# A change to a kernel

A Trainium2 kernel in raw Bass. Each change is traced through the code before it is run; then its result is given, and at the end why.

## The inputs

The reference program's inputs, by name, type and shape:

~~~text
x: float32 [4, 512, 512]
fside_BxSx1_0: float32 [4, 512, 1]
cond_2048: float32 [4, 512]
L1_cond_ada_w: float32 [512, 3072]
L1_cond_ada_b: float32 [3072]
L1_cond_qkv_w: float32 [512, 6144]
L1_cond_qkv_b: float32 [6144]
L1_cond_out_w: float32 [2048, 512]
L1_cond_out_b: float32 [512]
L1_cond_ffn_w1: float32 [512, 2048]
L1_cond_ffn_b1: float32 [2048]
L1_cond_ffn_w2: float32 [2048, 512]
L1_cond_ffn_b2: float32 [512]
~~~

## The kernel

This version passes the check below. Parts that the changes do not touch are left out, as marked.

~~~python
from contextlib import ExitStack
import numpy as np
import concourse.bass as bass
from concourse import mybir
F32 = mybir.dt.float32
F32R = mybir.dt.float32r
I32 = mybir.dt.int32
U16 = mybir.dt.uint16
BF16 = mybir.dt.bfloat16
F16 = mybir.dt.float16
ALU = mybir.AluOpType
ACT = mybir.ActivationFunctionType
AX = mybir.AxisListType
P = 128
B, T, D = 4, 512, 512
H, DH = 16, 128
F = 2048
# ... lines 18 to 20 left out
C = D // P
NT = T // P
KC = F // P
HALF = 1024
QUAD = 4
NHALF = 48
# ... lines 27 to 34 left out
ROWS = (slice(0, T // 2), slice(T // 2, T))
Y_PIECES = C + 1
LNS = 3
BANKS = {"out": (7, 4, 5, 6, 7), "mlp_out": (4, 5, 6, 7), "mlp_in": (4, 5, 6, 7, 0, 1, 2, 4, 5, 0, 1, 6, 7, 2, 0, 1)}
def mlp_in_users(bank, before=KC):
    return 1 + max((f for f in range(before) if BANKS["mlp_in"][f] == bank), default=-1)
# ... lines 41 to 47 left out
for _name, _n in (("bq", H), ("bk", H), ("bv", H), ("ob", C), ("b1", KC), ("b2", C),
                  ("ada_b", 6 * C), ("s", B * NT), ("cond", C * B)):
# ... lines 50 to 52 left out
def bisection_slots():
    places = [("out", u, r) for u in range(1, 4) for r in range(4)][2:-4]
    places += [("mlp_in", u, r) for u in range(4) for r in range(4) if (u or r == 3) and (u < 3 or r)]
    places += [("mlp_out", u, r) for u in range(4) for r in range(4)]
    del places[LEVEL - HEAD_STEPS]
    return {place: HEAD_STEPS + n for n, place in enumerate(places[:STEPS - HEAD_STEPS])}
SLOTS = bisection_slots()
OUT_TILES = NT
BACK_LAST = 7
OUT_HALVES = 6
RANK_SLOT = ("mlp_out", 1, 1)
LN1_SLOT = ("mlp_out", 3, 2)
ADA_STEP = 8
FAR = float(1 << 20)
UNIT = float(2.0 ** -(LEVEL + 1))
HOLD = 7
def places():
    place = {}
# ... lines 71 to 75 left out
    for unit in range(NUNIT):
        for j in range(2):
            place[unit_half(unit, j)] = (unit % 2, j)
# ... lines 79 to 87 left out
def unit_half(unit, j):
    return 22 + j if unit == 0 else NQKV + 2 * unit + j
def rows_half(n):
    at = n - unit_half(8, 0)
# ... lines 92 to 101 left out
PRE = tuple([v_half(1, 0), v_half(1, 1)] + [unit_half(u, j) for u in (6, 7, 8, 9) for j in range(2)])
EARLY = 4
ORDER = [n for n in range(EARLY)] + list(PRE) + [n for n in range(EARLY, NHALF) if n not in PRE]
AT = {n: k for k, n in enumerate(ORDER)}
AHEAD = EARLY + len(PRE)
# ... lines 107 to 110 left out
def mlp_place(n):
    return ("mlp_in", n // 4, n % 4) if n < KC else ("mlp_out", 0, n - KC)
# ... lines 113 to 118 left out
def is_first(b):
    return isinstance(b, int) and b == 0
def block_kernel(nc, x, cond, weights, ada_w, cols, out):
    ctx = ExitStack()
    with ctx:
# ... lines 124 to 159 left out
        gate_row = at("gate_row", [P, 2, D], F32, v_at)
        z = at("z", [P, NT, D], F32, v_at + 8192)
        x2 = at("x2", [P, NT, D], F32, v_at + 16384)
# ... lines 163 to 173 left out
        before = new("before", [P, P], F16)
        ada = new("ada", [P, 6 * C, B], F32)
        ada1 = new("ada1", [P, 2 * C], F32)
        ada2 = new("ada2", [P, 4 * C], F32)
# ... lines 178 to 209 left out
        gate_rows = nc.dram_tensor("gate_rows", (B * 2 * C, P), F32, kind="Internal").ap()
        by_rows = weights[unit_half(8, 0):unit_half(8, 0) + 8].rearrange("(u j) p n -> j p u n", j=2)
        bank = [ctx.enter_context(nc.psum_tensor(f"bank{i}", [P, 512], F32)) for i in range(8)]
# ... lines 213 to 232 left out
        zt_done, xt_full, xt_hi, xt_lo = sem("zt_done"), sem("xt_full"), sem("xt_hi"), sem("xt_lo")
        xt_lo0, xm_first = sem("xt_lo0"), sem("xm_first")
        f_done, g_done, h_hi, h_lo = sem("f_done"), sem("g_done"), sem("h_hi"), sem("h_lo")
        gates_turned, gates_copied = sem("gates_turned"), sem("gates_copied")
        y2_half, y2_tile, gated_ready, rows_saved, row_in = (sem("y2_half"), sem("y2_tile"), sem("gated_ready"),
# ... lines 238 to 247 left out
        y_added, y2_added = sem("y_added"), sem("y2_added")
        out_stored = sem("out_stored")
        waits_met = sem("waits_met")
        STORE_CREDIT = 16
# ... lines 252 to 256 left out
        def wait_apart(eng, signal, value):
            eng.wait_ge(signal, value)
            eng.sem_inc(waits_met, 1)
        desk_saved = [sem(f"desk_saved{i}") for i in range(DESKS)]
        def desk(k):
            turn = (k - EARLY) % DESKS
# ... lines 263 to 272 left out
        def w_wait(eng, b, n):
            if is_first(b) and n in PRE:
                eng.wait_ge(w_in[PLACE[n]], 16 * (w_credit(PLACE[n]) + before_in_place(n, PRE) + 1))
            elif is_first(b):
                eng.wait_ge(w_ready, AT[n] + 1)
            else:
                eng.wait_ge(w_in[PLACE[n]], b * (16 * USES[PLACE[n]]) + 16 * (TURN[n] + 1))
        @block.sync
        def _(sp):
            def save_split(k):
                n = ORDER[k]
                sp.wait_ge(w_ready, k + 1)
                if n in PRE:
# ... lines 286 to 292 stand in the diff
                    by = rows_half(ORDER[k])
                    if by is None:
                        sp.dma_start(wraw[:, k % 2, :], weights[ORDER[k]]).then_inc(raw_in[k % 2], 16)
                    else:
# ... lines 297 to 303 stand in the diff
                sp.wait_ge(w_saved[PLACE[n]], 16 * before_in_place(n, ORDER[:EARLY] + ORDER[AHEAD:]))
                sp.dma_start(w_place(n), scratch[n]).then_inc(w_in[PLACE[n]], 16)
            def load_split(b, n, freed, count):
                wait_apart(sp, freed, count)
                sp.dma_start(w_place(n), scratch[n]).then_inc(w_in[PLACE[n]], 16)
# ... lines 309 to 314 left out
            def load_qk(b, h):
                if h >= 2:
                    load_split(b, qk_half(h), k_done, b * H + (h - 1))
                else:
                    load_split(b, qk_half(h), y2_tile, b * OUT_TILES)
            def load_unit_half(b, u, half):
                n = unit_half(u, half)
                if u == 0:
                    load_split(b, n, v_done, b * H + H)
                elif u == 1:
                    load_split(b, n, k_done, b * H + (H - 1 + half))
                elif u in (2, 3) and half == 0:
                    load_split(b, n, pv_done, b * H + (H - 1 + u - 2))
                elif u < 6:
                    load_split(b, n, y_done, b * Y_PIECES + (u - 1 if u < 5 else Y_PIECES))
                elif u < 10:
                    load_split(b, n, f_done, b * KC + 4 * (u - 5))
# ... lines 332 to 336 left out
            def load_x(b):
                sp.dma_start(rank, seq(x_seq, b)).then_inc(xn_in, 16)
                row = cond[b:b + 1, :] if isinstance(b, int) else cond[bass.ds(b, 1), :]
                sp.dma_start(tb[:, :], row.to_broadcast([P, T])).then_inc(tb_in, 16)
            def load_x_again(b):
                sp.dma_start(xr[:, :, :].rearrange("p i d -> p (i d)"), seq(x_seq, b)).then_inc(xr_in, 16)
            def store(b):
                wait_apart(sp, y2_added, (b + 1) * OUT_TILES)
                sp.dma_start(seq(out_seq, b), x2[:, :, :].rearrange("p i d -> p (i d)"))\
                    .then_inc(out_stored, 16)
            def store_tile(t):
                wait_apart(sp, y2_added, (B - 1) * OUT_TILES + t + 1)
                sp.dma_start(out[B - 1].rearrange("(p i) d -> p i d", p=P)[:, t, :], x2[:, t, :])\
                    .then_inc(out_stored, 16)
            def save_gate_rows():
                wait_apart(sp, gates_copied, 1)
                sp.dma_start(gate_rows, gate_t[:, :]).then_inc(rows_saved, 16)
            def load_gate_row(b):
                wait_apart(sp, y_added, b + 1)
                rows = gate_rows.rearrange("(b k) p -> b (k p)", b=B)
                sp.dma_start(gate_row[:, :, :].rearrange("p k d -> p (k d)"), rows[b:b + 1].to_broadcast([P, 2 * D]))\
                    .then_inc(row_in, 16)
            def first_sequence():
                load_raw(2, AHEAD + 2)
                for k in range(EARLY):
                    save_split(k)
                wait_apart(sp, xm_ready, 1)
                load_x(1)
                save_gate_rows()
                for i in range(DESKS):
                    sp.wait_ge(desk_saved[i], 16 * len(range(i, len(PRE), DESKS)))
                for n in PRE:
                    if n in (v_half(1, 0), v_half(1, 1)):
                        load_ahead(n, v_done, QUAD)
                load_raw(AHEAD + 2, AT[unit_half(3, 0)])
                wait_apart(sp, pt_done, H * NT)
                load_x_again(1)
# ... lines 374 to 380 stand in the diff
                load_gate_row(0)
                load_raw(AT[unit_half(10, 0)] + 2, NHALF)
                save_split(NHALF - 2)
                save_split(NHALF - 1)
                for place in PLACES:
                    sp.wait_ge(w_saved[place], 16 * w_credit(place))
            def sequence(b, last=False):
# ... lines 388 to 391 left out
                if not last:
                    wait_apart(sp, xm_ready, b + 1)
# ... lines 394 to 403 left out
                if not last:
                    wait_apart(sp, pt_done, b * (H * NT) + H * NT)
# ... lines 406 to 414 left out
            sp.sem_inc(out_stored, STORE_CREDIT)
            for place in PLACES:
                sp.sem_inc(w_in[place], 16 * w_credit(place))
            for i in range(NT):
                sp.dma_start(rank[:, i * T:(i + 1) * T], x_seq[0][:, i * T:(i + 1) * T]).then_inc(x0_in[i], 16)
            sp.wait_ge(x0_in[NT - 1], 16)
            load_raw(0, 2)
            for c in range(C):
                sp.dma_start(adaw[:, c, :], ada_w[c * P:(c + 1) * P, :]).then_inc(ada_in, 16)
            load_x_again(0)
            first_sequence()
            for b in range(1, B - 1):
                sequence(b)
            sequence(B - 1, last=True)
            for t in range(OUT_TILES):
                store_tile(t)
            sp.wait_ge(out_stored, 16 * (B - 1 + OUT_TILES) + STORE_CREDIT)
        @block.gpsimd
        def _(pool):
            minus_inf = pool.to_reg(float("-inf"))
            nc.gpsimd.memset(ident[:, :], 0.0).then_inc(ident_zero, 1)
            nc.gpsimd.memset(ones[:, :], 1.0).then_inc(ident_zero, 1)
            nc.gpsimd.memset(minus_half[:, :], -0.5).then_inc(consts_ready, 1)
            nc.gpsimd.memset(big[:, :], BIG).then_inc(consts_ready, 1)
            nc.gpsimd.memset(minus_half_big[:, :], -BIG / 2).then_inc(consts_ready, 1)
# ... lines 440 to 454 left out
            def split_lo(k):
                region, half = PLACE[ORDER[k]]
                span = slice(half * HALF, (half + 1) * HALF)
# ... lines 458 to 461 left out
            def split_early(k):
                region, half = PLACE[ORDER[k]]
# ... lines 464 to 467 left out
            def first_rows_lo(b):
                for c in range(C):
                    pool.wait_ge(xt_full, (b * LNS + 2) * C + (c + 1))
                    pool.wait_ge(xt_hi, (b * LNS + 2) * C + (c + 1))
                    nc.gpsimd.tensor_tensor(xT[:, 1, c, ROWS[0]], tmp[:, c, ROWS[0]],
                                            xT[:, 0, c, ROWS[0]].bitcast(F32), ALU.subtract).then_inc(xt_lo0, 1)
            def scale_low():
                nc.gpsimd.tensor_scalar(low[:, :], keys16[:, :, 0], UNIT, None, ALU.mult).then_inc(low_scaled, 1)
            def split_on_desk(k):
                if k == HOLD:
                    wait_apart(pool, cand_ready, LEVEL + 1)
                turn = (k - EARLY) // DESKS
                if turn:
                    pool.wait_ge(desk_saved[(k - EARLY) % DESKS], 16 * turn)
# ... lines 482 to 486 left out
            def finish_modulation():
# ... lines 488 to 490 left out
                nc.gpsimd.tensor_tensor(ada[:, :, :], ada[:, :, :],
                                        ada_b.unsqueeze(2).to_broadcast([P, 6 * C, B]), ALU.add)
                pool.drain()
                for part in (1, 4):
                    nc.gpsimd.tensor_scalar(ada[:, part * C:(part + 1) * C, :], ada[:, part * C:(part + 1) * C, :],
                                            1.0, None, ALU.add)
                pool.drain()
                nc.gpsimd.tensor_copy(ada1[:, :], ada[:, 0:2 * C, 0]).then_inc(ada_ready, 1)
# ... lines 499 to 501 left out
                nc.gpsimd.tensor_tensor(gates[:, :, 1, :], gate2, b2.unsqueeze(1).to_broadcast([P, B, C]), ALU.mult)\
                    .then_inc(gated_ready, 1)
            def first_sequence():
                for k in range(AHEAD, NHALF):
                    if ORDER[k] == qk_half(4):
# ... lines 507 to 512 stand in the diff
            scale_low()
            for k in range(EARLY):
                split_early(k)
            for k in range(EARLY, AHEAD):
                split_on_desk(k)
            finish_modulation()
            first_sequence()
            for b in range(1, B):
                if b < B - 1:
                    clear_diagonal(b + 1, *range(NT))
                first_rows_lo(b)
        @block.scalar
        def _(act_e):
# ... lines 526 to 544 left out
                nc.scalar.mul(far_cand[:, :], cand[:, :], -FAR / unit(t, LEVEL)).then_inc(far_ready, 1)
                act_e.wait_ge(far_ready, t * 2 + 1)
                act_e.wait_ge(ties_counted, t + 1)
                nc.scalar.activation(low[:, :], low[:, :], ACT.Identity, bias=far_cand[:, :], scale=FAR / unit(t, LEVEL))\
                    .then_inc(far_ready, 1)
            def ln_root(k, lo=0, hi=NT):
# ... lines 551 to 558 stand in the diff
                    nc.scalar.activation(tmp[:, c, rows], bank[c][:, rows], ACT.Identity,
                                         bias=shift[:, c:c + 1], scale=scale1[:, c:c + 1]).then_inc(xt_full, 1)
            def split_hi(b, n, freed, count):
                if not is_first(b) or AT[n] < AHEAD:
                    return
                region, half = PLACE[n]
                act_e.wait_ge(freed, count)
                k = AT[n]
                if TURN[n]:
                    act_e.wait_ge(w_saved[PLACE[n]], 16 * before_in_place(n, ORDER[:EARLY] + ORDER[AHEAD:]))
# ... lines 569 to 577 left out
            def split_qk(b, h):
                if h >= 2:
                    split_hi(b, qk_half(h), k_done, b * H + (h - 1))
                else:
                    split_hi(b, qk_half(h), y2_tile, b * OUT_TILES)
            def split_unit(b, u, *halves_of_it):
                for half in halves_of_it or (0, 1):
                    n = unit_half(u, half)
                    if u == 0:
                        split_hi(b, n, v_done, b * H + H)
                    elif u == 1:
                        split_hi(b, n, k_done, b * H + H)
                    elif u < 6:
                        split_hi(b, n, y_done, b * Y_PIECES + (u - 1 if u < 5 else Y_PIECES))
                    elif u < 10:
                        split_hi(b, n, f_done, b * KC + 4 * (u - 5))
                    else:
                        split_hi(b, n, y2_half, b * OUT_HALVES + (2 * (u - 10) + half + 1))
            def v_part(b, idx):
                act_e.wait_ge(v_done, b * H + (idx + 1))
                if b and idx == 0:
                    act_e.wait_ge(y2_added, b * OUT_TILES)
                if idx == QUAD:
                    act_e.wait_ge(out_stored, b * 16 + STORE_CREDIT)
                bk = bank[4 + idx] if idx < 4 else bank[7]
                nc.scalar.copy(v[:, (idx // 4) % 2, 0, idx % 4, :], bk[:, :]).then_inc(v_hi, 1)
            def qk_part(b, h):
# ... lines 605 to 609 left out
                nc.scalar.activation(qk[:, 1, 0, :], bank[5 if h else 2][:, :], ACT.Identity,
                                     bias=col("bk", h))\
# ... lines 612 to 639 left out
            def refill(b, h, half):
                if h in (3, 7):
                    split_v(b, h // QUAD + 2, half)
                elif h == 11:
                    split_unit(b, 0, half)
            def sequence(b, last=False):
# ... lines 646 to 664 left out
                next_count(("out", 1, 3))
                split_unit(b, 2, 1)
                for r in range(4):
                    if r % 2 == 0:
                        split_unit(b, 3, r // 2)
# ... lines 670 to 678 stand in the diff
                    next_count(mlp_place(n))
                    f = n - GELU_LAG
                    if f < 0:
                        continue
                    act_e.wait_ge(f_done, b * KC + (f + 1))
                    if f >= 4:
                        act_e.wait_ge(h_lo, b * KC + (f - 3))
                    bk = bank[BANKS["mlp_in"][f]]
                    nc.scalar.activation(tmp[:, f % 4, :], bk[:, :], ACT.Gelu,
                                         bias=col("b1", f)).then_inc(g_done, 1)
                    nc.scalar.activation(act[:, 0, f, :], bk[:, :], ACT.Gelu,
# ... lines 690 to 692 left out
                    elif f % 4 == 1 and f > 4:
                        split_unit(b, 5 + f // 4, 1)
                for u in range(4):
                    for r in range(4):
# ... lines 697 to 700 left out
                        if 4 * u + r >= GELU_LAG:
                            next_count(("mlp_out", u, r))
                        if (u, r) == (0, 2):
                            split_unit(b, 10, 0)
                        elif (u, r) == (1, 2):
                            split_unit(b, 11, 0)
                        elif (u, r) == (2, 0):
                            split_unit(b, 11, 1)
                            if not last:
                                ln_root(b * LNS + LNS + 1)
                        elif not last and (u, r) in ((2, 3), (3, 1)):
                            split_v(b + 1, 0, u - 2)
                if not last:
                    ln_hi(b * LNS + LNS + 1, ada1[:, 0:C], ada1[:, C:2 * C])
# ... lines 715 to 723 left out
            act_e.wait_ge(ada_done, 1)
            nc.scalar.copy(ada[:, :, :].rearrange("p m b -> p (m b)"), bank[0][:, 0:6 * C * B]).then_inc(ada_raw, 1)
            ln_root(0, 0, NT // 2)
            act_e.wait_ge(ada_ready, 1)
            act_e.wait_ge(gates_turned, 1)
# ... lines 729 to 736 stand in the diff
                sequence(b)
            sequence(B - 1, last=True)
        @block.vector
        def _(dve):
            V = nc.vector
            def count(t, step):
                end = count_split(t)
                src = keys16[:, :end, 1] if step < LEVEL else low[:, :end]
                with nc.allow_low_precision(reason=EXACT):
                    V.tensor_scalar(passed_v[:, :end], src, cand[:, :], None, op0=ALU.is_ge, op1=ALU.add,
                                    accum_out=cnt_v[:, :]).then_inc(counted_v, 1)
                if is_t0(t):
                    far = TOP_BIT / (1 << step % LEVEL) / 2 * unit(t, step)
                    V.tensor_scalar(bounds[:, 0:1], cand[:, :], -far, None, ALU.add)
                    V.tensor_scalar(bounds[:, 1:2], cand[:, :], far, None, ALU.add)
# ... lines 752 to 756 left out
            def topk_rowmax(t):
# ... lines 758 to 765 left out
                src = small[:, COLS["s"][0]:COLS["s"][1]].rearrange("p (b i) -> p b i", b=B)
                V.tensor_scalar(scur[:, :], src[:, t, :], float(np.float32(T ** -0.5)), None, ALU.mult)
            def topk_adj(t, lo, hi):
                dve.wait_ge(xexp_done, t * NT + hi)
                V.reciprocal(rinv[:, lo:hi], nxsum[:, lo:hi])
                dve.drain()
                V.tensor_tensor(factor[:, lo:hi], rinv[:, lo:hi], scur[:, lo:hi], ALU.mult)
                dve.drain()
                dve.wait_ge(tb_in, t * 16 + 16)
                for i in range(lo, hi):
                    V.scalar_tensor_tensor(adj[:, i, :], tb[:, :], factor[:, i:i + 1], adj[:, i, :],
                                           ALU.mult, ALU.mult).then_inc(adj_ready, 1)
                dve.drain()
            def topk_keys(t, lo, hi):
                for i in range(lo, hi):
# ... lines 781 to 790 left out
            def topk_move(t, step):
# ... lines 792 to 796 left out
                else:
                    V.tensor_scalar(step_up[:, :], total(step)[:, 0:1], float(KTOP - P * NCOUNT // 2) - 0.5, bit,
                                    ALU.is_gt, ALU.mult)
                    dve.drain()
                    move = V.tensor_scalar(cand[:, :], cand[:, :], step_up[:, :], -bit / 2, ALU.add, ALU.add)
# ... lines 802 to 841 left out
            def normalise(k, src, parts, lo=0, hi=NT):
                take_moments(lo, hi, parts)
                scale_rows(k, src, lo, hi)
            def take_moments(lo, hi, parts):
                dve.drain()
                for i in range(lo, hi):
                    ins = V.bn_aggr(meanvar[:, i, :], stats[:, i, 0:parts, :].rearrange("p a s -> p (a s)"))
                ins.then_inc(var_ready, 1)
                dve.drain()
                for i in range(lo, hi):
                    V.tensor_scalar(var[:, i:i + 1], meanvar[:, i, 1:2], EPS, None, ALU.add)
                dve.drain()
            def scale_rows(k, src, lo, hi):
                dve.wait_ge(std_ready, k + 1)
                V.reciprocal(rstd[:, lo:hi], std[:, lo:hi])
                dve.drain()
                V.tensor_tensor(newt[:, lo:hi], rstd[:, lo:hi], rstd[:, lo:hi], ALU.mult)
                dve.drain()
                V.scalar_tensor_tensor(newt[:, lo:hi], newt[:, lo:hi], -0.5, var[:, lo:hi], ALU.mult, ALU.mult)
                dve.drain()
                V.scalar_tensor_tensor(rstd[:, lo:hi], newt[:, lo:hi], 1.5, rstd[:, lo:hi], ALU.add, ALU.mult)
                dve.drain()
                for i in range(lo, hi):
                    V.tensor_scalar(z[:, i, :], src[:, i, :], meanvar[:, i, 0:1], rstd[:, i:i + 1],
                                    ALU.subtract, ALU.mult).then_inc(z_ready, 1)
            def modulate_lo(k, rows=slice(0, T), done=xt_lo):
                for c in range(C):
                    dve.wait_ge(xt_full, k * C + (c + 1))
                    dve.wait_ge(xt_hi, k * C + (c + 1))
                    V.tensor_tensor(xT[:, 1, c, rows], tmp[:, c, rows], xT[:, 0, c, rows].bitcast(F32),
                                    ALU.subtract).then_inc(done, 1)
            def v_part(b, idx):
                dve.wait_ge(v_hi, b * H + (idx + 1))
                bk = bank[4 + idx] if idx < 4 else bank[7]
# ... lines 876 to 879 left out
            def qk_part(b, h):
# ... lines 881 to 883 left out
                biased_lo(qk[:, 1, 1, :], bank[5 if h else 2][:, :], col("bk", h), qk[:, 1, 0, :]).then_inc(k_lo, 1)
            def topk_under_head(t, h):
                if h == 0:
                    topk_rowmax(t)
                elif h == 1:
                    topk_adj(t, 0, 2)
                elif h == 2:
                    topk_adj(t, 2, NT)
                    topk_keys(t, 0, 1)
                elif h == 3:
                    topk_keys(t, 1, 3)
                elif h == 4:
                    topk_keys(t, 3, NT)
                    start_level(t, 0)
                elif h >= FIRST_TOTAL:
                    count(t, h + 1 - FIRST_TOTAL)
            def head(b, h, last):
                tile = h * NT
                for i in range(NT + 1):
# ... lines 903 to 909 left out
                    if i < NT:
                        V.tensor_scalar(nbias[:, i:i + 1], rowmax[:, i:i + 1], -SCALE, None, ALU.mult)\
                            .then_inc(nbias_ready, 1)
                    if i:
                        V.tensor_scalar(prob[:, i - 1, :], prob[:, i - 1, :], rinv[:, i - 1:i], None, ALU.mult)\
# ... lines 915 to 929 left out
            def gate(gated, u, bias, gates, bk, rows=slice(0, T)):
                V.tensor_scalar(yT[:, u, rows], bk[:, rows], col(bias, u), gates[:, u:u + 1],
                                ALU.add, ALU.mult).then_inc(gated, 1)
            def hidden_lo(b, f):
                dve.wait_ge(h_hi, b * KC + (f + 1))
                V.tensor_tensor(act[:, 1, f, :], tmp[:, f % 4, :], act[:, 0, f, :].bitcast(F32),
                                ALU.subtract).then_inc(h_lo, 1)
            def sequence(b, last=False):
                src = ada[:, 2 * C:6 * C, b] if isinstance(b, int) else \
                    ada[:, 2 * C:6 * C, bass.ds(b, 1)].rearrange("p c a -> p (c a)")
                V.tensor_copy(ada2[:, :], src)
# ... lines 941 to 945 left out
                    head(b, h, last)
                def step_at(place):
                    if not last and place in SLOTS:
                        topk_step(b + 1, SLOTS[place])
                def attn_gate(u, half=0):
                    dve.wait_ge(y_done, b * Y_PIECES + (u + 1 + half))
                    gate(y_gated, u, "ob", ada2[:, 0:C], bank[BANKS["out"][u + half]],
                         ROWS[half] if u == C - 1 else slice(0, T))
                def mlp_finish(t):
                    bk = bank[BANKS["mlp_out"][t]]
                    dve.wait_ge(y2_tile, b * OUT_TILES + (t + 1))
                    V.tensor_tensor(bk[:, :], bk[:, :], gate_row[:, 0, :], ALU.mult)
                    dve.drain()
                    V.tensor_tensor(x2[:, t, :], x2[:, t, :], bk[:, :], ALU.add).then_inc(y2_added, 1)
                def add_gated_bias():
                    dve.wait_ge(row_in, b * 16 + 16)
                    for i in range(NT):
                        V.tensor_tensor(x2[:, i, :], x2[:, i, :], gate_row[:, 1, :], ALU.add)
                    dve.drain()
                def add_back(u, base, bk, lo=0, hi=NT):
                    part = slice(u * P, (u + 1) * P)
                    return V.tensor_tensor(x2[:, lo:hi, part], base[:, lo:hi, part],
                                           bank[bk][:, 0:(hi - lo) * P].rearrange("p (i j) -> p i j", i=hi - lo),
                                           ALU.add)
# ... lines 970 to 985 left out
                attn_add(3, 0)
                dve.drain()
                row_stats(x2, 0, 0, D, range(0, NT // 2))
                normalise(b * LNS + 2, x2, 1, 0, NT // 2)
                attn_gate(3, 1)
# ... lines 991 to 999 stand in the diff
                                xm[:, :, :].rearrange("p i d -> p (i d)"), ALU.add)
                dve.drain()
                for n in range(KC + LOW_LAG):
                    step_at(mlp_place(n))
                    if n >= LOW_LAG:
                        hidden_lo(b, n - LOW_LAG)
                for u in range(4):
                    for r in range(4):
                        if 4 * u + r >= LOW_LAG:
                            step_at(("mlp_out", u, r))
                        if not last and ("mlp_out", u, r) == RANK_SLOT:
                            next_modulation(b + 1)
                            topk_mask(b + 1)
                            row_stats(xm, 0, 0, D)
                            normalise(b * LNS + LNS + 1, xm, 1)
                add_gated_bias()
                for t in range(OUT_TILES - 1):
                    mlp_finish(t)
                if not last:
                    modulate_lo(b * LNS + LNS + 1)
                mlp_finish(OUT_TILES - 1)
            def next_modulation(t):
                src = ada[:, 0:2 * C, t] if isinstance(t, int) else \
                    ada[:, 0:2 * C, bass.ds(t, 1)].rearrange("p c a -> p (c a)")
                V.tensor_copy(ada1[:, :], src)
            topk_rowmax(0)
            topk_adj(0, 0, 2)
            topk_adj(0, 2, NT)
            topk_keys(0, 0, NT)
            start_level(0, 0)
# ... lines 1030 to 1032 left out
            row_stats(xm, 0, 0, D, range(0, NT // 2))
            take_moments(0, NT // 2, 1)
            masked_rows(NT // 2, NT).then_inc(xm_ready, 1)
            scale_rows(0, xm, 0, NT // 2)
            row_stats(xm, 0, 0, D, range(NT // 2, NT))
            normalise(1, xm, 1, NT // 2, NT)
            modulate_lo(0, ROWS[0])
            modulate_lo(1, ROWS[1])
# ... lines 1041 to 1043 left out
            for b in range(1, B - 1):
                sequence(b)
            sequence(B - 1, last=True)
        @block.tensor
        def _(pe):
            def mm3(dst, w_hi_ap, w_lo_ap, x_hi_ap, x_lo_ap, first, last):
                pe.matmul(dst, w_hi_ap, x_hi_ap, start=first, stop=False)
                pe.matmul(dst, w_hi_ap, x_lo_ap, start=False, stop=False)
                return pe.matmul(dst, w_lo_ap, x_hi_ap, start=False, stop=last)
# ... lines 1053 to 1070 left out
            def transpose_z(k, tiles=range(NT), chunks=range(C)):
                for i in tiles:
                    pe.wait_ge(z_ready, k * NT + (i + 1))
                    for c in chunks:
                        ins = pe.transpose(bank[c][:, i * P:(i + 1) * P], z[:, i, c * P:(c + 1) * P], ident[:, :])
                        if i == tiles[-1]:
                            ins.then_inc(zt_done, 1)
            def v_mm(bk, m, c):
                part, rows = slice(c * T, (c + 1) * T), slice(m * P, (m + 1) * P)
                return mm3(bk[:, :], xT[:, 0, c, rows], xT[:, 1, c, rows], w[:, 0, 0, part], w[:, 0, 1, part],
                           c == 0, c == C - 1)
            def first_v_tiles(b):
                for c in range(C):
                    if c % 2 == 0:
                        w_wait(pe, b, v_half(0, c // 2))
                    part = slice(c * T, (c + 1) * T)
                    pe.wait_ge(xt_hi, (b * LNS + 1) * C + (c + 1))
# ... lines 1088 to 1092 left out
                    for m in range(NT - 1):
                        ins = pe.matmul(bank[4 + m][:, :], xT[:, 1, c, m * P:(m + 1) * P], w[:, 0, 0, part],
                                        start=False, stop=c == C - 1)
                        if c == C - 1:
                            ins.then_inc(v_done, 1)
            def v_tiles_by_rows():
                for c in range(C):
                    if c % 2 == 0:
                        w_wait(pe, 0, v_half(0, c // 2))
                    part = slice(c * T, (c + 1) * T)
                    pe.wait_ge(xt_hi, c + 1)
                    for m in range(NT // 2):
# ... lines 1105 to 1110 stand in the diff
                    pe.wait_ge(xt_lo, c + 1)
                    for m in range(NT // 2):
                        ins = pe.matmul(bank[4 + m][:, :], xT[:, 1, c, m * P:(m + 1) * P], w[:, 0, 0, part],
                                        start=False, stop=c == C - 1)
                        if c == C - 1:
                            ins.then_inc(v_done, 1)
                for c in range(C):
                    pe.wait_ge(xt_hi, C + c + 1)
                    pe.wait_ge(xt_lo, C + c + 1)
                    ins = v_mm(bank[6], NT // 2, c)
                ins.then_inc(v_done, 1)
            def v_tile(b, idx):
# ... lines 1123 to 1125 left out
                for c in range(C):
                    if m == 0 and c % 2 == 0:
                        w_wait(pe, b, v_half(q, c // 2))
                    ins = v_mm(bank[7], m, c)
                ins.then_inc(v_done, 1)
            def qk_proj(b, h):
                w_wait(pe, b, qk_half(h))
                for which, done in ((0, q_done), (1, k_done)):
                    bk = bank[(4 if h else 1) + which]
                    if h == 1:
                        pe.wait_ge(v_lo, b * H + (which + 1))
                    for c in range(C):
                        part = slice((h % 2) * HALF + c * 2 * P + which * P, (h % 2) * HALF + c * 2 * P + which * P + P)
                        ins = mm3(bk[:, :], w[:, 1, 0, part], w[:, 1, 1, part], xT[:, 0, c, :], xT[:, 1, c, :],
                                  c == 0, c == C - 1)
                    ins.then_inc(done, 1)
            def head(b, h, last):
                pe.wait_ge(q_lo, b * H + (h + 1))
                pe.wait_ge(k_lo, b * H + (h + 1))
                for i in range(NT):
                    rows = slice(i * P, (i + 1) * P)
                    mm3(bank[i][:, :], qk[:, 0, 0, rows], qk[:, 0, 1, rows], qk[:, 1, 0, :], qk[:, 1, 1, :],
# ... lines 1148 to 1154 left out
                if h == H - 1:
                    wide(b, "out", 0, 9, KC - 1, y_done)
                    wide(b, "out", 1, 0, 6, y_done)
                pe.wait_ge(prob_ready, b * (H * NT) + (h * NT + NT))
                for j in range(NT):
                    for i in range(NT):
                        ins = pe.transpose(bank[j][:, i * P:(i + 1) * P], prob[:, i, j * P:(j + 1) * P], ident[:, :])
                    ins.then_inc(pt_done, 1)
                if h + QUAD < H:
                    v_tile(b, h + QUAD)
                elif h < H - 1:
# ... lines 1166 to 1174 left out
                for j in range(NT):
                    pe.wait_ge(pt_lo, b * (H * NT) + (h * NT + j + 1))
                    part = slice(m * P, (m + 1) * P)
                    ins = mm3(bank[6][:, :], v[:, q % 2, 0, j, part], v[:, q % 2, 1, j, part],
                              probT[:, 0, j, :], probT[:, 1, j, :], j == 0, j == NT - 1)
                ins.then_inc(pv_done, 1)
            def transpose_back(b, u, gated, back, tiles=range(NT), half=0):
                pe.wait_ge(gated, b * Y_PIECES + (u + 1 + half))
                for i in tiles:
                    bk, at = (BACK_LAST, i - NT // 2) if half else (u, i)
                    ins = pe.transpose(bank[bk][:, at * P:(at + 1) * P], yT[:, u, i * P:(i + 1) * P], ident[:, :])
                ins.then_inc(back, 1)
            def wide(b, phase, u, lo, hi, done, rows=slice(0, T), half=0):
                for kc in range(lo, hi):
                    if kc % 8 == 0:
                        w_wait(pe, b, unit_half(u, kc // 8))
                    if kc >= KC - 2:
                        pe.wait_ge(o_lo, b * H + (kc + 2))
                    part = slice(kc * P, (kc + 1) * P)
                    ins = mm3(bank[BANKS[phase][u + half]][:, rows], w[:, u % 2, 0, part], w[:, u % 2, 1, part],
                              act[:, 0, kc, rows], act[:, 1, kc, rows], kc == 0, kc == KC - 1)
                    if kc == KC - 1:
                        ins.then_inc(done, 1)
            def mlp_out(b, last):
                def out_mm(t, kc):
                    region, half = PLACE[unit_half(8 + kc // 4, kc % 4 // 2)]
                    rows = slice(t * P, (t + 1) * P)
                    parts = w[:, region, :, half * HALF:(half + 1) * HALF].rearrange("p a (u k n) -> p a u k n", u=C, k=2)
                    return mm3(bank[BANKS["mlp_out"][t]][:, :], act[:, 0, kc, rows], act[:, 1, kc, rows],
                               parts[:, 0, :, kc % 2, :], parts[:, 1, :, kc % 2, :], kc == 0, kc == KC - 1)
                for kc in range(0, KC - 4, 2):
                    w_wait(pe, b, unit_half(8 + kc // 4, kc % 4 // 2))
                    pe.wait_ge(h_lo, b * KC + (kc + 2))
                    for t in range(OUT_TILES):
                        if kc == 0:
                            pe.wait_ge(h_hi, b * KC + mlp_in_users(BANKS["mlp_out"][t]))
                        out_mm(t, kc)
                        ins = out_mm(t, kc + 1)
                        if t == OUT_TILES - 1:
                            ins.then_inc(y2_half, 1)
                        if t % 2:
                            between(b, ("mlp_out", kc // 4, kc % 4 + t // 2), last)
                for half in range(2):
                    w_wait(pe, b, unit_half(11, half))
                pe.wait_ge(h_lo, b * KC + KC)
                for t in range(OUT_TILES):
                    for kc in range(KC - 4, KC):
                        ins = out_mm(t, kc)
                    ins.then_inc(y2_tile, 1)
                    between(b, ("mlp_out", 3, t), last)
            def between(b, place, last):
                if last:
                    return
                if place in SLOTS:
                    take_total(b + 1, SLOTS[place])
                if place == RANK_SLOT:
                    take_ranks(b + 1)
                if place == LN1_SLOT:
                    transpose_z(b * 2 + 2)
            def mlp_in(b, last):
                def mm_hi(f, c, rows):
                    part = slice(c * T + f * P, c * T + (f + 1) * P)
                    pe.matmul(bank[4 + f][:, rows], w[:, 0, 0, part], xT[:, 0, c, rows], start=c == 0, stop=False)
                    pe.matmul(bank[4 + f][:, rows], w[:, 0, 1, part], xT[:, 0, c, rows], start=False, stop=False)
                def mm_lo(f, c, rows):
                    part = slice(c * T + f * P, c * T + (f + 1) * P)
                    return pe.matmul(bank[4 + f][:, rows], w[:, 0, 0, part], xT[:, 1, c, rows], start=False,
                                     stop=c == C - 1)
                def mm(f, c, rows=slice(0, T)):
                    unit = 4 + f // 4
                    part = slice(c * T + (f % 4) * P, c * T + (f % 4 + 1) * P)
                    return mm3(bank[BANKS["mlp_in"][f]][:, rows], w[:, unit % 2, 0, part], w[:, unit % 2, 1, part],
                               xT[:, 0, c, rows], xT[:, 1, c, rows], c == 0, c == C - 1)
                for half in range(2):
                    for c in range(C):
# ... lines 1250 to 1255 stand in the diff
                            if not half and c == 0 and BANKS["mlp_in"][f] == BACK_LAST:
# ... lines 1257 to 1262 stand in the diff
                        else:
                            pe.wait_ge(xt_lo0, b * C + (c + 1))
                        for f in range(4):
                            ins = mm_lo(f, c, ROWS[half])
                            if half and c == C - 1:
                                ins.then_inc(f_done, 1)
                between(b, ("mlp_in", 0, 3), last)
                for f in range(4, KC):
                    if mlp_in_users(BANKS["mlp_in"][f], f):
                        pe.wait_ge(h_hi, b * KC + mlp_in_users(BANKS["mlp_in"][f], f))
                    for c in range(C):
                        if f % 4 == 0 and c % 2 == 0:
                            w_wait(pe, b, unit_half(4 + f // 4, c // 2))
                        ins = mm(f, c)
                    ins.then_inc(f_done, 1)
                    between(b, ("mlp_in", f // 4, f % 4), last)
            def sequence(b, first=False, last=False):
                if first:
                    v_tiles_by_rows()
                else:
                    pe.wait_ge(y2_added, b * OUT_TILES - 1)
                    first_v_tiles(b)
                qk_proj(b, 0)
                if not first:
                    pe.wait_ge(y2_added, b * OUT_TILES)
# ... lines 1288 to 1291 left out
                wide(b, "out", 0, KC - 1, KC, y_done)
                between(b, ("out", 1, 2), last)
                wide(b, "out", 1, 10, KC, y_done)
# ... lines 1295 to 1300 left out
                wide(b, "out", 3, 0, KC, y_done, ROWS[0])
                transpose_back(b, 2, y_gated, y_back)
                wide(b, "out", 3, 0, 2, y_done, ROWS[1], 1)
                transpose_back(b, 3, y_gated, y_back, range(0, NT // 2))
                wide(b, "out", 3, 2, KC, y_done, ROWS[1], 1)
# ... lines 1306 to 1308 left out
                mlp_out(b, last)
            pe.wait_ge(consts_ready, CONSTS)
            c0 = COLS["cond"][0]
            for step in range(STEPS):
# ... lines 1313 to 1316 left out
                if step >= ADA_STEP:
                    m = step - ADA_STEP
                    for c in range(C):
                        ins = pe.matmul(bank[0][:, m * B:(m + 1) * B], adaw[:, c, m * P:(m + 1) * P],
                                        small[:, c0 + c * B:c0 + (c + 1) * B], start=c == 0, stop=c == C - 1)
            ins.then_inc(ada_done, 1)
# ... lines 1323 to 1355 left out
def kernel(x, fside_BxSx1_0, cond_2048, L1_cond_ada_w, L1_cond_ada_b, L1_cond_qkv_w, L1_cond_qkv_b,
# ... lines 1357 to 1363 left out
    def columns(a):
# ... lines 1365 to 1378 left out
~~~

## The check

Each version is built for the chip and then run in the instruction-level simulator with its race detector on. The run must end, and the outputs must be finite and agree with the reference within bounds. A version can fail by a data race, a semaphore race, a deadlock, NaN or inf, wrong values, a read of memory that it has not written, or a refusal by the build. The simulator fills memory that was never written with NaN and refuses most reads of bytes that still belong to an earlier tile.

## Change 1, to the kernel above

~~~diff
--- before.py
+++ after.py
@@ -286,7 +286,7 @@
                     sp.dma_start(scratch[n], desk(k).bitcast(F32)).then_inc(desk_saved[(k - EARLY) % DESKS], 16)
                 else:
                     sp.dma_start(scratch[n], w_place(n)).then_inc(w_saved[PLACE[n]], 16)
-            def load_raw(lo, hi):
+            def load_raw(lo, hi, saves=True):
                 for k in range(lo, hi):
                     if k >= 2:
                         sp.wait_ge(w_ready, k - 1)
@@ -297,7 +297,7 @@
                         at = (by[0] % 2 * 4 + 2 * by[1]) * P
                         sp.dma_start(wraw[:, k % 2, :].rearrange("p (u n) -> p u n", u=C),
                                      by_rows[by[0] // 2][:, :, at:at + 2 * P]).then_inc(raw_in[k % 2], 16)
-                    if k >= EARLY + 2:
+                    if k >= EARLY + 2 and saves:
                         save_split(k - 2)
             def load_ahead(n, freed, count):
                 wait_apart(sp, freed, count)
@@ -374,7 +374,10 @@
                 load_raw(AT[unit_half(3, 0)], AT[unit_half(10, 0)])
                 for u in (6, 7, 8, 9):
                     if u == 7:
-                        load_raw(AT[unit_half(10, 0)], AT[unit_half(10, 0)] + 2)
+                        for half in range(2):
+                            save_split(AT[unit_half(5, half)])
+                    elif u == 8:
+                        load_raw(AT[unit_half(10, 0)], AT[unit_half(10, 0)] + 2, saves=False)
                     for half in range(2):
                         load_ahead(unit_half(u, half), f_done, 4 * (u - 5))
                 sp.wait_ge(rows_saved, 16)
@@ -507,6 +510,8 @@
                         clear_diagonal(1, 0, 1)
                     if ORDER[k] == qk_half(5):
                         clear_diagonal(1, 2, 3)
+                    if ORDER[k] == unit_half(5, 0):
+                        first_rows_lo(0)
                     split_lo(k)
             clear_diagonal(0, *range(NT))
             pool.wait_ge(cand_ready, 1)
@@ -551,8 +556,10 @@
                 act_e.wait_ge(var_ready, k + 1)
                 nc.scalar.activation(std[:, lo:hi], meanvar[:, lo:hi, 1], ACT.Sqrt, bias=eps[:, :])\
                     .then_inc(std_ready, 1)
-            def ln_hi(k, shift, scale1, rows=slice(0, T)):
+            def ln_hi(k, shift, scale1, rows=slice(0, T), root_at=None):
                 for c in range(C):
+                    if c == root_at:
+                        ln_root(k + 1, NT // 2, NT)
                     act_e.wait_ge(zt_done, k * C + (c + 1))
                     nc.scalar.activation(xT[:, 0, c, rows], bank[c][:, rows], ACT.Identity,
                                          bias=shift[:, c:c + 1], scale=scale1[:, c:c + 1]).then_inc(xt_hi, 1)
@@ -670,9 +677,8 @@
                     next_count(("out", 2, r))
                 split_unit(b, 4)
                 ln_root(b * LNS + 2, 0, NT // 2)
-                ln_hi(b * LNS + 2, ada2[:, C:2 * C], ada2[:, 2 * C:3 * C], ROWS[0])
+                ln_hi(b * LNS + 2, ada2[:, C:2 * C], ada2[:, 2 * C:3 * C], ROWS[0], C - 1)
                 split_unit(b, 5, 0)
-                ln_root(b * LNS + 3, NT // 2, NT)
                 ln_hi(b * LNS + 3, ada2[:, C:2 * C], ada2[:, 2 * C:3 * C], ROWS[1])
                 split_unit(b, 5, 1)
                 for n in range(KC + GELU_LAG):
@@ -729,8 +735,7 @@
             nc.scalar.copy(gate_t[:, :], bank[4][0:B * 2 * C, 0:P]).then_inc(gates_copied, 1)
             for i in range(DESKS):
                 act_e.wait_ge(desk_saved[i], 16 * len(range(i, len(PRE), DESKS)))
-            ln_hi(0, ada1[:, 0:C], ada1[:, C:2 * C], ROWS[0])
-            ln_root(1, NT // 2, NT)
+            ln_hi(0, ada1[:, 0:C], ada1[:, C:2 * C], ROWS[0], C // 2)
             ln_hi(1, ada1[:, 0:C], ada1[:, C:2 * C], ROWS[1])
             sequence(0)
             for b in range(1, B - 1):
@@ -991,9 +996,8 @@
                 attn_add(3, 1).then_inc(y_added, 1)
                 dve.drain()
                 row_stats(x2, 0, 0, D, range(NT // 2, NT))
-                if is_first(b):
-                    modulate_lo(b * LNS + 2, ROWS[0], xt_lo0)
-                normalise(b * LNS + 3, x2, 1, NT // 2, NT)
+                take_moments(NT // 2, NT, 1)
+                scale_rows(b * LNS + 3, x2, NT // 2, NT)
                 modulate_lo(b * LNS + 3, ROWS[1])
                 V.tensor_tensor(x2[:, :, :].rearrange("p i d -> p (i d)"),
                                 x2[:, :, :].rearrange("p i d -> p (i d)"),
@@ -1105,6 +1109,7 @@
                         x_hi = xT[:, 0, c, m * P:(m + 1) * P]
                         pe.matmul(bank[4 + m][:, :], x_hi, w[:, 0, 0, part], start=c == 0, stop=False)
                         pe.matmul(bank[4 + m][:, :], x_hi, w[:, 0, 1, part], start=False, stop=False)
+                pe.wait_ge(xt_full, C)
                 transpose_z(0, range(NT // 2, NT))
                 for c in range(C):
                     part = slice(c * T, (c + 1) * T)
@@ -1250,6 +1255,7 @@
                         if c % 2 == 0:
                             w_wait(pe, b, unit_half(4, c // 2))
                         if not half and c == C - 1:
+                            pe.wait_ge(xt_full, (b * LNS + 2) * C + C - 1)
                             transpose_z(b * 2 + 1, range(NT // 2, NT), range(C - 1))
                         pe.wait_ge(xt_hi, (b * LNS + 2 + half) * C + (c + 1))
                         for f in range(4):
@@ -1257,6 +1263,7 @@
                                 pe.wait_ge(y_added, b + 1)
                             mm_hi(f, c, ROWS[half])
                         if not half and c == C - 1:
+                            pe.wait_ge(xt_full, (b * LNS + 2) * C + C)
                             transpose_z(b * 2 + 1, range(NT // 2, NT), range(C - 1, C))
                         if half:
                             pe.wait_ge(xt_lo, (2 * b + 2) * C + (c + 1))
~~~

### Trace

1. The hunks, in order.
 - `load_raw` gains `saves=True` and skips `save_split(k - 2)` when it is false: sync queue, `wraw`, `raw_in`, `w_saved`.
 - The SP first sequence now saves unit 5's halves at `u == 7` and loads raw for unit 10 at `u == 8`.
 - Pool runs `first_rows_lo(0)` just before `split_lo` of `unit_half(5, 0)`: `xT` low, `tmp`, `xt_lo0`.
 - `ln_hi` gains `root_at`, issuing `ln_root(k + 1, 2, 4)` before chunk `root_at`: `std`, `std_ready`, `var_ready`.
 - Act sequence: root moves to c = 3 of the first-half `ln_hi`. Act start: root moves to c = 2 of `ln_hi(0)`.
 - DVE: `modulate_lo(..., xt_lo0)` goes, and `normalise` is written as its two calls.
 - PE: three new `xt_full` waits before `transpose_z` of rows 2 and 3, banks 0 to 3.

2. Indices. `unit_half(11, 1)` must be 47 with NHALF = 48, so NQKV = 24 and unit 5 is 34, 35, unit 10 is 44, 45. PRE has 10 entries, so AHEAD = 14. Units 6 to 9 (36..43) are in PRE, so ORDER ends 34, 35, 44, 45, 46, 47 at k = 42..47. Thus AT of unit 5 is 42, 43 and AT of unit 10 is 44, 45. The old `load_raw(44, 46)` saved 42 and 43; the new code saves exactly those. The later `load_raw(46, 48)` saves 44 and 45, then 46 and 47 follow. No save is lost or doubled, so the final `w_saved[place]` waits get their counts.

3. Can unit 7 overwrite unit 5 before it is saved? Unit 7 lands in places (1, 0) and (1, 1), as unit 5 does. The saves are still issued before `load_ahead(unit_half(7, half))`, which keeps the printed `sp.wait_ge(w_saved[PLACE[n]], 16 * before_in_place(...))`. A full DMA count means landed data, so the order holds by semaphore and not by queue.

4. Does delaying raw 44 and 45 stop anybody? SP waits: f_done 4, w_ready 43, w_ready 44, f_done 8, then raw 44, raw 45, f_done 12, f_done 16. The first reader of raw 44 is act's `split_unit(b, 10, 0)` at mlp_out (0, 2); splits of units 6 to 9 return at `AT[n] < AHEAD`. f_done 8 needs unit 5, whose raw 42 and 43 were loaded in `load_raw(38, 44)`. f_done 12 and 16 use PRE loads of units 6 and 7, issued earlier on SP. `wraw` slot 0 is rewritten after `wait_ge(w_ready, 43)`, slot 1 after 44, as before. No cycle.

5. Pool's new call, b = 0: it waits `xt_full` and `xt_hi` at 9, 10, 11, 12, from `ln_hi(2)`. Does act need Pool past k = 41 to get there? Act runs `split_unit(b, 4)` (k = 40, 41), `ln_root(2)`, `ln_hi(2)`, and only then `split_unit(b, 5, 0)` (k = 42). PE's `unit_half(4, ...)` waits need w_ready 41 and 42, which precede the new call. Unit 5's low split only feeds f >= 4. Not closed yet: c = 3 now depends on `ln_root(3)`.

6. `ln_root(3, 2, 4)` waits `var_ready` 4. That is DVE's `take_moments(2, 4, 1)`, after `attn_gate(3, 1)` (y_done 5) and `attn_add(3, 1)`. The back-transpose call for half 1 lies in left-out lines. Yet mlp_in's first trip, at f = 3 (bank 7 = BACK_LAST), waits `y_added` b + 1, which that add supplies; with PE in order, the transpose must be issued before this point. It needs units up to 3 only. Had `modulate_lo(2, ROWS[0])` stayed on DVE before `take_moments`, it would wait xt_full 12, which act gives only after the root: a cycle. The diff removes it, so act c = 3 goes ahead.

7. PE under the new root: c = 0, 1, 2 need xt_hi 9..11 and xt_lo0 1..3; act produces its part before the root and Pool the rest. At c = 3 PE waits xt_full 11, available before the root. Then z_ready for rows 2 and 3 needs `scale_rows(3)`, which needs std_ready 4 from the root. Then xt_hi 12, then xt_full 12, both from act c = 3, whose `zt_done` 12 came from the first-half transposes. xt_lo0 4 comes from Pool. All reachable. For b = 1 the same values are 23 and 24 from (5)*4, matching k = 5.

8. PSUM: does a transpose into `bank[c][:, 256:512]` meet act reading `bank[c][:, 0:256]`? The Trainium skill's PSUM page says any same bank and quadrant pair of engines collides, even at different columns. Previously z_ready carried the order, since the root followed all of `ln_hi`. Now the root precedes c = 3, so bank 3 is the exposed one. Chunks 0..2 wait xt_full 11, raised by the second read of bank 2; chunk 3 waits xt_full 12. Both reads of each bank precede its `xt_full` on a FIFO engine. Closed by those waits. While act reads bank 3, PE writes banks 0..2 only.

9. The start. `ln_hi(0)` c = 2 issues `ln_root(1, 2, 4)`, waiting var_ready 2. DVE reaches it after `scale_rows(0)` and `row_stats` on `xm`, with no printed wait on `ln_hi`. z_ready for rows 2 and 3 may now come before c = 2, 3 are read, and `pe.wait_ge(xt_full, C)` covers all four banks before `transpose_z(0, range(2, 4))`. Act's c = 2, 3 need only zt_done 3 and 4 from the first-half transposes. PE already passed xt_hi 4, after that root, so nothing circular.

10. Data of `first_rows_lo(0)`. It reads `tmp` and the high `xT` of ROWS[0] after both semaphores. Who overwrites `tmp`? `ln_hi(3)` writes ROWS[1] only; Gelu f = 0 waits f_done 1, which PE raises after waiting xt_lo0 1..4. Is old `xT` low still being read by PE projections? Pool's xt_hi 9 follows zt_done 9, a PE completion after those matmuls, and matmuls complete in program order. Operands are in SBUF with an elementwise subtract, legal on Pool. Its neighbours on Pool use different buffers: the call writes `xT`, `split_lo` deals with weights.

11. Counts. `xt_lo0` for b = 0 is now 1..4 by Pool; then Pool gives 5..8 at b = 1, matching `b * C + c + 1`. All its increments now come from one engine. `xt_lo` is untouched: 8 from the start, 9..12 from `modulate_lo(3)`. `std_ready` keeps one increment per root, in the order 0, 1, 2, 3.

12. DVE hunk: `normalise` is `take_moments` then `scale_rows` with the same arguments, drains included. Lost waits on xt_full 9..12 at b = 0: `modulate_lo(3)` waits 13 and beyond, so DVE catches up before later shared writes. `meanvar[:, 2:4]` and `std[:, 2:4]` are apart from the first half's columns, and the root waits var_ready before reading.

13. Weighing. The riskiest new access is the transpose into bank 3 while act may still read it for `tmp`; `pe.wait_ge(xt_full, (b * LNS + 2) * C + C)` closes it. The riskiest cycle, root at c = 3 against the old DVE low half, is removed by moving that work to Pool. Left-out bodies of `split_lo` and the PE lines before `mlp_in` leave a small residue. The forecast is a pass.

Verdict before the run: it passes the check (chance of passing: 90 in 100).

### Result

The version passed the check. It also gave the right result on a Trainium2 chip.

## Why change 1 passed

A near version failed with a data race:

~~~text
PsumBankConflict: PSUM bank conflict (core 0): PE WRITE(bank3) and the earlier Activation READ(bank3) both use PSUM bank 3, partitions 0-31, and nothing orders them: the earlier instruction is Activation instruction #54 and engine PE is only synchronized with Activation instructions through #53.
Prior Instruction I-1225 : ACT Activation out=[dt.float32@tmp_68_set+1536:[[2048, 128], [1, 256]]] in=[dt.float32@bank3_set:[[512, 128], [1, 256]], dt.float32@ada1_78_set+3:[[8, 128], [1, 1]], dt.float32@ada1_78_set+7:[[8, 128], [1, 1]], 0] func=ActivationFunctionType.Identity  update:S[xt_full]++1
[cut]
~~~

From that version to this one (the hunks that bear on the fault; 8 others are left out):

~~~diff
--- before.py
+++ after.py
@@ -1116,4 +1110,5 @@
                         pe.matmul(bank[4 + m][:, :], x_hi, w[:, 0, 0, part], start=c == 0, stop=False)
                         pe.matmul(bank[4 + m][:, :], x_hi, w[:, 0, 1, part], start=False, stop=False)
+                pe.wait_ge(xt_full, C)
                 transpose_z(0, range(NT // 2, NT))
                 for c in range(C):
@@ -1263,4 +1256,5 @@
                             w_wait(pe, b, unit_half(4, c // 2))
                         if not half and c == C - 1:
+                            pe.wait_ge(xt_full, (b * LNS + 2) * C + C - 1)
                             transpose_z(b * 2 + 1, range(NT // 2, NT), range(C - 1))
                         pe.wait_ge(xt_hi, (b * LNS + 2 + half) * C + (c + 1))
@@ -1270,4 +1264,5 @@
                             mm_hi(f, c, ROWS[half])
                         if not half and c == C - 1:
+                            pe.wait_ge(xt_full, (b * LNS + 2) * C + C)
                             transpose_z(b * 2 + 1, range(NT // 2, NT), range(C - 1, C))
                         if half:
~~~

The weak place is PE writing rows 2 and 3 into a bank that act still reads. `ln_hi` reads each bank twice: one `activation` raises `xt_hi`, the next fills `tmp` and raises `xt_full`. With the root formerly after all of `ln_hi`, `z_ready` for those rows came through `std_ready` and so followed every read. Now the root is issued before c = 2 at the start and before c = 3 in `sequence`, so `z_ready` no longer covers the later reads, and `xt_hi` covers only the first read of a bank.

The near version lacks `pe.wait_ge(xt_full, C)`. Its message names the `xt_full` activation into `tmp_68_set+1536` with `ada1_78_set+3`: c = 3 of `ln_hi(0)`. PE is synchronized through #53, likely the `xt_hi` activation just before it, by `pe.wait_ge(xt_hi, c + 1)`; #54 is the second read. `transpose_z(0, range(NT // 2, NT))` then likely gives the PE write to bank 3. The added wait orders it.

In `mlp_in` the wait at `C` does the same for bank 3 in `sequence`. The wait at `C - 1` repeats an order already there: at c = 2 PE waits for the third `xt_lo0` of the sequence, which Pool raises only after `xt_full` has reached `(b * LNS + 2) * C + 3`. Removing either alone was not run. The rule is the Trainium skill's: two engines on one PSUM bank and quadrant collide even at different columns. The message applies it.

The trace in hindsight. Steps 8 and 9 decided it; step 9 names the pair of the near version's message. One false statement, step 8: "PE writes banks 0..2 only". After `xt_hi` 12, `mm_hi` also writes `bank[4 + f]`, banks 4 to 7, while act may still read bank 3; those are other banks, so the conclusion stands. Step 10's "`split_lo` deals with weights" rests partly on a left-out body, and step 6 on left-out back-transpose lines. The pass settles both for the simulator, and the chip result agrees. Step 6's cycle, had `modulate_lo` stayed before `take_moments`, is sound from the code but not run.

To carry over. When a root or other producer is moved between the reads of several PSUM banks, check that each later write to a bank waits on the last read of it, here `xt_full`, and not only on the first, `xt_hi`.
